# A change to a kernel

A Trainium2 kernel in Tile. Each change is traced through the code before it is run; then its result is given, and at the end why.

## The inputs

From the reference program:

~~~python
kernel_name = 'mk_conv_attn_hybrid_d4_conv_nchw96_3f3673'
~~~

The reference program's inputs, by name, type and shape:

~~~text
x: float32 [4, 96, 64, 64]
L0_conv_Win: float32 [192, 96]
L0_conv_conv_w: float32 [192, 1, 3, 3]
L0_conv_conv_b: float32 [192]
L0_conv_sel_w: float32 [4, 38, 192]
L0_conv_dt_w: float32 [4, 192, 6]
L0_conv_dt_b: float32 [4, 192]
L0_conv_A_logs: float32 [768, 16]
L0_conv_Ds: float32 [768]
L0_conv_ln_g: float32 [192]
L0_conv_ln_b: float32 [192]
L0_conv_Wout: float32 [96, 192]
L1_conv_w1: float32 [576, 96]
L1_conv_g1: float32 [576]
L1_conv_b1: float32 [576]
L1_conv_m1: float32 [576]
L1_conv_v1: float32 [576]
L1_conv_wd: float32 [576, 1, 3, 3]
L1_conv_gd: float32 [576]
L1_conv_bd: float32 [576]
L1_conv_md: float32 [576]
L1_conv_vd: float32 [576]
L1_conv_w2: float32 [96, 576]
L1_conv_g2: float32 [96]
L1_conv_b2: float32 [96]
L1_conv_m2: float32 [96]
L1_conv_v2: float32 [96]
L2_attn_w1: float32 [192, 96]
L2_attn_bn1_gamma: float32 [192]
L2_attn_bn1_beta: float32 [192]
L2_attn_bn1_mean: float32 [192]
L2_attn_bn1_var: float32 [192]
L2_attn_r: float32 [192, 192]
L2_attn_i: float32 [192, 192]
L2_attn_rb: float32 [192]
L2_attn_ib: float32 [192]
L2_attn_w2: float32 [96, 192]
L2_attn_bn2_gamma: float32 [96]
L2_attn_bn2_beta: float32 [96]
L2_attn_bn2_mean: float32 [96]
L2_attn_bn2_var: float32 [96]
L2_ffn_W1: float32 [384, 96]
L2_ffn_b1: float32 [384]
L2_ffn_W2: float32 [96, 384]
L2_ffn_b2: float32 [96]
L3_attn_Wqkv: float32 [96, 288]
L3_attn_bqkv: float32 [288]
L3_attn_Wff: float32 [96, 96]
L3_attn_bff: float32 [96]
L3_ffn_W1: float32 [384, 96]
L3_ffn_b1: float32 [384]
L3_ffn_W2: float32 [96, 384]
L3_ffn_b2: float32 [96]
~~~

## The kernel

This version passes the check below. Parts that the changes do not touch are left out, as marked.

~~~python
from contextlib import ExitStack
import numpy as np
import concourse.bass as bass
import concourse.tile as tile
from concourse import mybir
from concourse._compat import with_exitstack
F32 = mybir.dt.float32
F16 = mybir.dt.float16
F8 = mybir.dt.float8e5
AF = mybir.ActivationFunctionType
ALU = mybir.AluOpType
AX = mybir.AxisListType
PSUM = bass.MemoryType.PSUM
B, C, H, W = 4, 96, 64, 64
L = H * W
K, NS, R, DI = 4, 16, 6, 192
NE = R + 2 * NS
HID, NT1 = 576, 5
FF = 4 * C
CH = 512
NCH = L // CH
# ... lines 22 to 32 stand in the diff
COLS = [
    ("convb_a", 1), ("convb_b", 1), ("ds_a", 4), ("ds_b", 4), ("one", 1),
    ("lng_a", 1), ("lng_b", 1), ("lnb_a", 1), ("lnb_b", 1),
    ("gd", 5), ("bd", 5), ("md", 5), ("vd", 5),
    ("g2", 1), ("b2", 1), ("m2", 1), ("v2", 1),
    ("bn2_g", 1), ("bn2_b", 1), ("bn2_m", 1), ("bn2_v", 1),
    ("f2_b1", 3), ("f2_b2", 1), ("f3_b1", 3), ("f3_b2", 1), ("bff", 1),
]
PREP = [("alog", 96), ("wd", 6 * NG)]
ROWS = [
    ("convw", 9 * DI), ("g1", HID), ("b1", HID), ("m1", HID), ("v1", HID), ("g2", C), ("v2", C),
    ("bn1_g", DI), ("bn1_b", DI), ("bn1_m", DI), ("bn1_v", DI), ("bn2_g", C), ("bn2_v", C),
# ... lines 45 to 51 stand in the diff
    at, out = 0, {}
    for name, n in fields:
        out[name] = slice(at, at + n)
        at += n
    return out, at
COL, NCOL = _offsets(COLS)
PRE, NPRE = _offsets(PREP)
ROW, NROW = _offsets(ROWS)
CS, NCS = _offsets(CST)
@with_exitstack
def hybrid_kernel(ctx: ExitStack, tc: tile.TileContext, a: dict):
    nc = tc.nc
    mm = nc.tensor.matmul
    act = nc.scalar.activation
    load = nc.sync.dma_start
    store = nc.sync.dma_start
    pool = lambda name, bufs=1, **kw: ctx.enter_context(tc.tile_pool(name=name, bufs=bufs, **kw))
    small = pool("small")
# ... lines 70 to 84 stand in the diff
    cols = small.tile([128, NCOL], F32, name="cols")
    cst = small.tile([128, NCS], F32, name="cst")
    def const(name, rows=slice(0, 128)):
        return cst[rows, CS[name]]
    def col(name, i=0, rows=slice(0, 128)):
        at = COL[name].start + i
        return cols[rows, at : at + 1]
    def load_row(out, name):
        load(out, a["rows"][:, ROW[name]].partition_broadcast(out.shape[0]))
        return out
    def rsqrt(out, var):
        act(out, var, AF.Ln, bias=eps[: out.shape[0]])
        act(out, out, AF.Exp, scale=-0.5)
# ... lines 98 to 102 left out
    sp = pool("scan", bufs=2)
    bp = pool("beside", bufs=2)
    xp = small.tile([128, H + 2, W + 2], F32, name="xp")
    nc.gpsimd.memset(xp, 0.0)
    nc.gpsimd.memset(xp[C : C + 1], 1.0)
    xn = xp[:, 1 : H + 1, 1 : W + 1]
    def xn_rows(c, rows=128):
# ... lines 110 to 121 stand in the diff
        for i in range(sets):
            t = dram1.tile(shape, F32, name=f"{name}{i}")
            if zero is not None:
# ... lines 125 to 141 stand in the diff
        return t.rearrange("p (a b) -> p a b", a=RPC)
    def view(t, o, c):
# ... lines 144 to 149 stand in the diff
    aneg = small.tile([128, 96], F32, name="aneg")
    ds_a = small.tile([128, 1], F32, name="ds_a")
    ds_b = small.tile([64, 1], F32, name="ds_b")
    w1 = small.tile([128, HID], F32, name="w1")
    w2 = small.tile([128, NT1 + 1, C], F32, name="w2")
    wkv = small.tile([128, 2 * C], F32, name="wkv")
    wq = small.tile([C, C + 1], F32, name="wq")
    wff = small.tile([C, C], F32, name="wff")
    wa1 = small.tile([128, DI], F32, name="wa1")
    wa2 = small.tile([128, 2, C], F32, name="wa2")
    wout_bias = small.tile([C, 1], F32, name="wout_bias")
    wc_a = small.tile([128, C], F32, name="wc_a")
    wc_b = small.tile([128, C], F32, name="wc_b")
    rdid = small.tile([128, DI], F32, name="rdid")
    rib = small.tile([128, DI], F32, name="rib")
    m2 = small.tile([128, C], F32, name="m2")
    sd, td = (small.tile([128, NT1], F32, name=n) for n in ("sd", "td"))
    t2, ta2 = (small.tile([C, 1], F32, name=n) for n in ("t2", "ta2"))
    diags = dram1.tile([128, 6 * NG, 32], F32, name="diags")
    ffn = [(small.tile([128, FF], F8, name=f"w1q{n}"), small.tile([128, 3, C], F8, name=f"w2q{n}"),
            small.tile([128, 4], F32, name=f"bq{n}")) for n in range(2)]
    def side_by_side(*stages):
        stages = list(stages)
        while stages:
            for s in list(stages):
                did = next(s, None)
                if did is None:
# ... lines 177 to 179 left out
    def scratch(t):
        at = 0
        def take(parts, *shape):
            nonlocal at
            n = int(np.prod(shape))
            at += n
            out = t[:parts, at - n : at]
            return out if len(shape) == 1 else out.rearrange("p (a b) -> p a b", b=shape[1])
        return take
    def first_weights():
        take = scratch(big("weights"))
        win = take(128, DI)
        load(win, a["win_t"])
# ... lines 193 to 199 stand in the diff
        act(aneg, pre[:, PRE["alog"]], AF.Exp)
        nc.vector.tensor_scalar(aneg, aneg, -1.0, None, ALU.mult)
        nc.vector.reduce_sum(ds_a, cols[:, COL["ds_a"]], axis=AX.X)
        nc.vector.reduce_sum(ds_b, cols[:64, COL["ds_b"]], axis=AX.X)
    def later_weights():
        for t, n in ((w1, "w1_t"), (w2, "w2_t"), (wkv, "wkv"), (wq, "wq_t"), (wff, "wff"), (wa2, "wa2_t")):
            load(t, a[n])
        take = scratch(big("weights"))
        wo_a, wo_b = take(128, C), take(64, C)
        load(wo_a, a["wout_t"][0:128])
        load(wo_b, a["wout_t"][128:DI])
        p = bank()
        mm(p[:C, 0:1], lhsT=wo_a, rhs=col("lnb_a"), start=True, stop=False)
        mm(p[:C, 0:1], lhsT=wo_b, rhs=col("lnb_b", rows=slice(0, 64)), start=False, stop=True)
        nc.vector.tensor_copy(wout_bias, p[:C, 0:1])
        nc.vector.tensor_scalar(wo_a, wo_a, col("lng_a"), None, ALU.mult)
        nc.vector.tensor_scalar(wo_b, wo_b, col("lng_b", rows=slice(0, 64)), None, ALU.mult)
        for wc, lo in ((wc_a, 0), (wc_b, 128)):
            p = bank()
            mm(p[:, :C], lhsT=const("cen_a")[:, lo : lo + 128], rhs=wo_a, start=True, stop=False)
# ... lines 220 to 237 left out
        for part in range(3):
            n = 2 * NG
            dg = take(128, n, 32)
            at = PRE["wd"].start + n * part
# ... lines 242 to 263 left out
        for at in (0, 1):
            load(rib[64 * at : 64 * at + 1], a["rib"][at : at + 1])
            nc.vector.tensor_scalar(rib[64 * at : 64 * at + 1], rib[64 * at : 64 * at + 1], 64.0, None, ALU.mult)
        yield 3.0
        for n, (wq1, wq2, bq) in zip(("f2", "f3"), ffn):
            w1f, w2f = take(128, FF), take(128, 3, C)
            b8 = bp.tile([128, 4], F8, name="b8", bufs=1)
            load(w1f, a[f"{n}_w1_t"])
            load(w2f, a[f"{n}_w2_t"])
            nc.vector.tensor_copy(wq1, w1f, saturate=False)
            nc.vector.tensor_copy(wq2, w2f, saturate=False)
            at = COL[f"{n}_b1"].start
            nc.vector.tensor_copy(b8, cols[:, at : at + 4], saturate=False)
            nc.vector.tensor_copy(bq, b8)
            yield 2.0
        nc.vector.memset(m2, 0.0)
    def group_norm(b):
        def chunks():
            for c in range(NCH):
                t = tmp("x")[:C]
                load(t, a["x"][b][:, chunk(c)])
                yield c, t
# ... lines 286 to 293 stand in the diff
            nc.vector.bn_stats(st[:, c, :], t)
# ... lines 295 to 302 stand in the diff
        nc.vector.tensor_copy(gm[:, 0:1], p[:C, 0:1])
        nc.vector.tensor_sub(gm[:, 1:2], mv[:, 0:1], gm[:, 0:1])
        nc.vector.scalar_tensor_tensor(gm[:, 1:2], gm[:, 1:2], gm[:, 1:2], mv[:, 1:2], ALU.mult, ALU.add)
        p = bank()
        mm(p[:C, 0:1], lhsT=grp, rhs=gm[:, 1:2], start=True, stop=True)
        rsqrt(gm[:, 2:3], p[:C, 0:1])
        nc.vector.scalar_tensor_tensor(gm[:, 3:4], gm[:, 0:1], -1.0, gm[:, 2:3], ALU.mult, ALU.mult)
        for c, t in again:
            act(xp[:C, 1 + c * RPC : 1 + (c + 1) * RPC, 1 : W + 1], split(t),
                AF.Identity, scale=gm[:, 2:3], bias=gm[:, 3:4])
            yield 1.2
    def input_conv(u, c):
        ua, ub = u
        pa, pb = (bank(), bank()), bank()
        for t in range(9):
            dy, dx = divmod(t, 3)
            rhs = [xp[:, e * RPC + dy : e * RPC + dy + RPC, dx : dx + W] for e in (c, c + 1)]
# ... lines 320 to 324 left out
        for e in (0, 1):
            cs = chunk(c + e)
            act(ua[:, cs], pa[e], AF.Identity, bias=col("convb_a"))
            for dup in (0, 64):
                act(ub[dup : dup + 64, cs], pb[64 * e : 64 * e + 64], AF.Identity,
                    bias=col("convb_b", rows=slice(64 * e, 64 * e + 64)))
        with tc.high_priority():
            cs = slice(c * CH, (c + 2) * CH)
            act(ua[:, cs], ua[:, cs], AF.Silu)
            last = act(ub[:, cs], ub[:, cs], AF.Silu)
            with tc.issue_after(last.ins):
                nc.scalar.preload_act_table_set("natural_log_exp_and_others")
    def scan_inputs(b, u, o, c):
# ... lines 338 to 340 left out
        mm(p, lhsT=sel[:, o, 0, :], rhs=view(ua, o, c), start=True, stop=False)
        mm(p, lhsT=sel[:, o, 1, :], rhs=view(ub, o, c), start=False, stop=True)
        xd = tmp("xd")
        act(xd, p, AF.Identity, bias=col("one"))
# ... lines 345 to 347 left out
        for part in range(3):
            p = bank()
            if part < 2:
                mm(p, lhsT=dtw[:, o + 2 * part, 0:128], rhs=xd, start=True, stop=True)
                at = [(slice(0, 128), o + 2 * part, slice(0, 128))]
            else:
                for e in (0, 1):
                    mm(p[64 * e : 64 * e + 64], lhsT=dtw[:, o + 2 * e, 128:DI], rhs=xd, start=True, stop=True)
                at = [(slice(64 * e, 64 * e + 64), o + 2 * e, slice(128, DI)) for e in (0, 1)]
            z = tmp("z")
            act(z, p, AF.Abs)
            act(z, z, AF.Exp, scale=-1.0)
            act(z, z, AF.Ln, bias=1.0)
            yield 1.2
            nc.vector.scalar_tensor_tensor(p, p, 0.0, z, ALU.max, ALU.add)
            g = tmp("g")
            nc.vector.tensor_mul(split(g), split(p), view(ub if part == 2 else ua, o, c))
            nc.scalar.copy(z, p)
            yield 1.2
            for rows, k, ch in at:
                store(d_delta[k][i][c][ch], z[rows])
                store(d_du[k][i][c][ch], g[rows])
    def skip_term(b, u, c):
        for t, lo, d in ((u[0], 0, ds_a), (u[1], 128, ds_b)):
# ... lines 372 to 405 stand in the diff
        before = None
        for at, (k, n, c) in enumerate(steps):
            scanned[b] = at
            nxt = fresh(at + 1) if at + 1 < len(steps) else None
            if nxt is not None:
                if need is not None:
                    need(at + 1)
                load_states(nxt, 0)
# ... lines 414 to 452 stand in the diff
                                beside.pop(0)
# ... lines 454 to 470 stand in the diff
    def turn(b):
# ... lines 472 to 504 stand in the diff
            mm(p, lhsT=const("cen_a")[:, lo : lo + 128], rhs=y[0], start=True, stop=False)
            mm(p, lhsT=const("cen_b")[:, lo : lo + 128], rhs=y[1], start=False, stop=True)
            s = tmp("sq")
            act(s, p, AF.Square)
            q.append(s)
            yield 2.0
        v = bank()
        mm(v[:C], lhsT=const("mean_a"), rhs=q[0], start=True, stop=False)
        mm(v[:C], lhsT=const("mean_b"), rhs=q[1], start=False, stop=True)
        r = tmp("r")
        rsqrt(r[:C], v[:C])
        po = bank()
# ... lines 517 to 532 stand in the diff
        slot = 0
        def hidden(xin, g):
            nonlocal slot
            p = bank()
# ... lines 537 to 548 stand in the diff
            yield 3.6
            for q, groups in enumerate(quads):
                coming = list(quads[q + 1]) if q + 1 < len(quads) else []
                here, ready = ready, []
                for out in ((0, 1) if len(groups) == 4 else (0,)):
                    where = [(i, out) for i in range(4)] if len(groups) == 4 else [(i, o) for o in (0, 1) for i in (0, 1)]
                    for _ in range(2):
                        if coming:
                            ready.append(hidden(xin, coming.pop(0)))
                    p = bank()
                    for dx in range(3):
# ... lines 560 to 566 stand in the diff
            o = [tmp("o"), tmp("o")]
            for out in (0, 1):
                po = bank()
                for q in range(NQ):
                    mm(po[:C], lhsT=w2[:, q, :], rhs=h2[2 * q + out], start=q == 0, stop=False)
                mm(po[:C], lhsT=w2[:, NQ + out, :], rhs=h2[2 * NQ], start=False, stop=True)
                yield 4.4
                for half in (0, 1):
                    nc.vector.scalar_tensor_tensor(
                        o[half].rearrange("p (r o w) -> p r o w", o=2, w=W)[:C, :, out, :],
                        split(po[:C])[:, 4 * half : 4 * half + 4, :], t2,
                        xin[:C, 8 * half + 1 + out : 8 * half + 8 + out : 2, 1 : W + 1], ALU.add, ALU.add,
                    )
            for half in (0, 1):
                store(d_x2[im][:C, chunk(2 * c + half)], o[half][:C])
                yield from layer_norm(o[half][:C], xn_rows(2 * c + half, C), C)
        def outputs(first, last):
            for c in range(first, last - 1, -1):
                yield from scan_output(b, c)
        yield from outputs(7, 5)
        for c in (3, 2, 1, 0):
            yield from side_by_side(rows(c), outputs(2 * c - 2, max(2 * c - 3, 0)) if c > 0 else iter(()))
    def layer_norm(x, out, rows=128):
        p = bank()
        mm(p, lhsT=const("cen", slice(0, x.shape[0])), rhs=x, start=True, stop=True)
        r = tmp("r")
        act(r, p, AF.Square)
        yield 1.2
        v = bank()
        mm(v, lhsT=const("mean"), rhs=r, start=True, stop=True)
        rsqrt(r, v)
        yield 1.2
        if out.dtype == F8:
            nc.vector.tensor_tensor(out, r, p, ALU.mult, saturate=False)
        else:
            nc.vector.tensor_mul(out, split(r[:rows]), split(p[:rows]))
# ... lines 603 to 609 stand in the diff
            mm(p, lhsT=wq1[:, m * 128 : (m + 1) * 128], rhs=xq, start=True, stop=True)
# ... lines 611 to 617 stand in the diff
            mm(p[:C], lhsT=wq2[:, m, :], rhs=hq[:, m, :], start=m == 0, stop=m == 2)
# ... lines 619 to 629 stand in the diff
        tok = xn.rearrange("p a b -> p b a")
        for hh in range(2):
            hs = slice(hh * C, (hh + 1) * C)
            d = big("d").rearrange("p (h n) -> p h n", h=C)
            for g in range(16):
                p = bank()
                for e in range(4):
                    for s in (0, 64):
                        mm(p[s : s + 64, e * C : (e + 1) * C], lhsT=tok[:, g * 4 + e, :], rhs=wa1[:, hs],
                           start=True, stop=True)
                yield 1.5
                nc.vector.scalar_tensor_tensor(
                    d[:, :, g * 4 : g * 4 + 4].rearrange("p h n -> p n h"),
                    p[:, : 4 * C].rearrange("p (n h) -> p n h", n=4), 0.0,
                    rdid[:, hs].unsqueeze(1).to_broadcast([128, 4, C]), ALU.max, ALU.mult,
                )
                if g == 0:
                    for at in (0, 64):
                        one = d[at : at + 1, :, 0]
                        nc.vector.tensor_add(one, one, rib[at : at + 1, hs])
# ... lines 650 to 660 left out
            for g in range(16):
# ... lines 662 to 667 left out
                act(f[:, :, g * 4 : g * 4 + 4].rearrange("p h k -> p k h"),
                    p[:, : 4 * C].rearrange("p (k h) -> p k h", k=4), AF.Relu)
            v = big("v").rearrange("p (n h) -> p n h", n=64)
            for g in range(C // 8):
                p = bank()
                for e in range(8):
                    for s in (0, 64):
                        mm(p[s : s + 64, e * 64 : (e + 1) * 64], lhsT=f[:, g * 8 + e, :],
                           rhs=const("r2")[:, s : s + 64], start=True, stop=True)
                yield 2.0
                nc.scalar.copy(v[:, :, g * 8 : g * 8 + 8].rearrange("p n h -> p h n"),
                               p.rearrange("p (h n) -> p h n", h=8))
            yf = big("y")[:, :L]
            y = yf.rearrange("p (a b) -> p a b", a=64)
            load(yf[C:], a["zeros"][: 128 - C])
            for g in range(8):
                tab = tmp("tab").rearrange("p (a b) -> p a b", a=8)
                load(tab, a["gtab"][:, g * 8 : g * 8 + 8, :])
                p = bank()
                for e in range(8):
                    mm(p[:C, e * 64 : (e + 1) * 64], lhsT=v[:, g * 8 + e, :], rhs=tab[:, e, :], start=True, stop=True)
# ... lines 689 to 725 stand in the diff
                nc.vector.tensor_add(vk, vk, pg[:C, :C])
        yield from spectral(b, layer_2_ffn_and_keys)
        nc.vector.tensor_mul(vk, vk, const("mask", slice(0, C)))
        p = bank()
        mm(p[:C, :C], lhsT=vk, rhs=wff, start=True, stop=True)
        m1 = bp.tile([C, C], F32, name="m1", bufs=1)
        nc.vector.tensor_copy(m1, p[:C, :C])
        p = bank()
        mm(p[: C + 1, :C], lhsT=wq, rhs=m1, start=True, stop=True)
        nc.vector.tensor_copy(m2[: C + 1], p[: C + 1, :C])
# ... lines 736 to 745 stand in the diff
        yield from group_norm(b)
        u = big("ua")[:, :L], big("ub")[:, :L]
        for c in range(0, NCH, 2):
            yield from input_conv(u, c)
            for e in (c, c + 1):
                yield from skip_term(b, u, e)
                yield from scan_inputs(b, u, 0, e)
                traced[0] += 1
        for c in range(NCH):
            yield from scan_inputs(b, u, 1, c)
            traced[0] += 1
    def tail(b):
        yield from turn(b)
        yield from conv_block(b)
    def run(stage):
        for _ in stage:
            pass
    traced = [0]
    first = front(0, traced)
    def need(n):
        while traced[0] < min(n + 1 if n < 2 * NCH else 2 * NCH, 2 * NCH):
            next(first, None)
    for b in range(B):
        if b == 0:
            beside = [(first, REST_WORK, TILES // 2), (later_weights(), PREP_WORK, TILES // 16),
                      (front(1, [0]), FRONT_WORK, 7 * TILES // 16)]
        else:
            tiles = TILES if b + 1 < B else 3 * TILES // 4
            total = MIDDLE_WORK + LAYERS_WORK + (FRONT_WORK if b + 1 < B else 0.0)
            share = lambda work: (work, work / total * tiles)
            beside = [(turn(b - 1), *share(20.0))]
            if b + 1 < B:
                beside.append((front(b + 1, [0]), *share(FRONT_WORK)))
            beside += [(conv_block(b - 1), *share(MIDDLE_WORK)), (layers_2_and_3(b - 1), *share(LAYERS_WORK))]
            if b + 1 == B:
# ... lines 781 to 788 stand in the diff
def _constants():
    f = np.float32
    i64 = np.arange(64)
    def pack(fields, width, values):
        out = np.zeros((128, width), f)
# ... lines 794 to 797 left out
    cen = np.eye(DI) - 1.0 / DI
    th = 2 * np.pi * np.outer(i64, i64) / 64
    c, s = np.cos(th), np.sin(th)
    r1 = np.block([[c, -s], [s, c]])
    r2 = np.block([[c, s], [-s, c]])
    padded = np.zeros((128, H + 2, W + 2), f)
# ... lines 804 to 810 stand in the diff
        "cen": np.pad(np.eye(C) - 1.0 / C, (0, 128 - C)), "mean": np.pad(np.full((C, C), 1.0 / C), (0, 128 - C)),
        "r1": r1, "r2": r2, "mask": np.kron(np.eye(6), np.full((16, 16), 0.25)),
    })
    phi = 2 * np.pi * (i64[:, None, None] * i64[None, :, None] / 4096 + i64[:, None, None] * i64[None, None, :] / 64)
    c, s = np.cos(phi) / 64, np.sin(phi) / 64
    etab = np.concatenate([np.concatenate([c, -s], 2), np.concatenate([s, c], 2)], 0)
    gtab = np.concatenate([c, -s], 0)
    return {"cst": cst, "etab": etab.astype(f), "gtab": gtab.astype(f), "zeros": np.zeros((64, L), f), "padded": padded}
def _layout(v):
    def column(x):
        x = np.asarray(x)
        x = x.reshape(x.shape[0], -1)
        return np.pad(x, ((0, 128 - x.shape[0]), (0, 0)))
    def tiles(x, n):
        x = np.asarray(x)
        x = np.pad(x, [(0, n * 128 - x.shape[0])] + [(0, 0)] * (x.ndim - 1))
        return np.moveaxis(x.reshape(n, 128, *x.shape[1:]), 0, 1)
    def rows128(x, first=0):
        return np.pad(x, [(first, 128 - first - x.shape[0])] + [(0, 0)] * (x.ndim - 1))
    l0 = {k[8:]: np.asarray(x) for k, x in v.items() if k.startswith("L0_conv_")}
# ... lines 831 to 835 left out
    ds = l0["Ds"].reshape(K, DI).T
    one = np.zeros(128, np.float32)
    one[[38, 102]] = 1.0
    wd = np.zeros((4, 32, NG, 2, 3), np.float32)
    for o in (0, 1):
        wd[o : o + 3, :, :, o] = l1["wd"].reshape(NG, 32, 3, 3).transpose(2, 1, 0, 3)
    w2 = tiles(l1["w2"].T, NT1)
    cols = {
        "convb_a": l0["conv_b"][:128], "convb_b": np.tile(l0["conv_b"][128:], 2), "one": one,
# ... lines 845 to 851 stand in the diff
    }
    for n in ("gd", "bd", "md", "vd"):
        cols[n] = np.concatenate([tiles(l1[n], NT1)[:, :NQ], np.tile(l1[n][128 * NQ :], 2)[:, None]], 1)
    for n in ("g2", "b2", "m2", "v2"):
        cols[n] = l1[n]
    for n, w in ff.items():
        cols[f"{n}_b1"] = tiles(w["b1"], 3)
        cols[f"{n}_b2"] = w["b2"]
    rows = {
        "convw": l0["conv_w"].reshape(DI, 9).T, "g1": l1["g1"], "b1": l1["b1"], "m1": l1["m1"], "v1": l1["v1"], "g2": l1["g2"], "v2": l1["v2"],
        "bn1_g": l2["bn1_gamma"], "bn1_b": l2["bn1_beta"], "bn1_m": l2["bn1_mean"], "bn1_v": l2["bn1_var"],
# ... lines 863 to 869 stand in the diff
    for k in range(K):
        at = 64 * (k // 2)
        sel[:, k % 2, 0, at : at + NE] = selw[:128, k]
        sel[:64, k % 2, 1, at : at + NE] = selw[128:, k]
        dtw[at + 2 * NS : at + NE + 1, k] = dt[:, k]
    wqkv, bqkv = l3["Wqkv"], l3["bqkv"]
    out = {
        "x": np.asarray(v["x"]).reshape(B, C, L),
        "cols": np.concatenate([column(cols[n]) for n, _ in COLS], 1),
        "pre": np.concatenate([column(cols[n]) for n, _ in PREP], 1),
        "rows": np.concatenate([np.asarray(rows[n]).reshape(1, -1) for n, _ in ROWS], 1),
        "win_t": rows128(l0["Win"].T),
        "sel": sel, "dtw": dtw,
        "wout_t": l0["Wout"].T,
        "w1_t": rows128(l1["w1"].T), "w2_t": np.concatenate([w2, np.roll(w2[:, NQ:], 64, 0)], 1),
        "wa1_t": l2["w1"].T, "wa2_t": rows128(l2["w2"].T.reshape(2, C, C).transpose(1, 0, 2)),
        "rib": np.stack([l2["rb"], l2["ib"]]),
# ... lines 887 to 909 left out
~~~

## The check

Each version is built for the chip and then run in the instruction-level simulator with its race detector on. The run must end, and the outputs must be finite and agree with the reference within bounds. A version can fail by a data race, a semaphore race, a deadlock, NaN or inf, wrong values, a read of memory that it has not written, or a refusal by the build. The simulator fills memory that was never written with NaN and refuses most reads of bytes that still belong to an earlier tile. Tile gives a tile its slot at its first write; tiles of one tag take their slots in the order in which the code first writes them, while other ready work may be reordered; a deadlock over slots is found when the kernel is built.

## Change 1, to the kernel above

~~~diff
--- before.py
+++ after.py
@@ -22,11 +22,11 @@
 RPC = CH // W
 NTOK = L // 128
 NI, NJ = DI // 32, NS // 4
-POOL_C = (1, 3, 6, 8, 10, 13, 15, 18, 20, 22)
 ROWB = 256
 TILES = K * NCH * NI * NJ
-SCAN = {"rep_d": 6, "rep_g": 6, "rep_B": 5, "rep_C": 5, "db": 3, "hs": 2, "hc": 7, "yt": 2}
-TMP = 11
+SCAN = {"rep_d": 3, "rep_g": 3, "rep_BC": 5, "db": 3, "hs": 2, "hc": 4}
+POOL_C = (1, 3, 6, 8, 10)
+TMP = 10
 KORDER = (0, 1, 3, 2)
 FRONT_WORK, REST_WORK, PREP_WORK, MIDDLE_WORK, LAYERS_WORK = 320.0, 260.0, 30.0, 410.0, 460.0
 NQ, NG, NPAIR = 4, HID // 32, H // 2
@@ -45,7 +45,7 @@
     ("rd", DI), ("id", DI),
 ]
 CST = [
-    ("ident", 128), ("cen_a", ROWB), ("cen_b", ROWB), ("stack", 32), ("diag", 32), ("grp", C), ("mean_a", C), ("mean_b", C),
+    ("ident", 128), ("two", 128), ("cen_a", ROWB), ("cen_b", ROWB), ("stack", 32), ("diag", 32), ("grp", C), ("mean_a", C), ("mean_b", C),
     ("cen", 128), ("mean", 128), ("r1", 128), ("r2", 128), ("mask", C),
 ]
 def _offsets(fields):
@@ -70,15 +70,22 @@
     psum = pool("psum", space=PSUM)
     dram1 = pool("dram1", space=bass.MemoryType.DRAM)
     dram2 = pool("dram2", bufs=2, space=bass.MemoryType.DRAM)
-    BANKS = {"mm": 3, "da": 2, "h": 2, "y": 1}
-    alone = []
+    BANKS = {"mm": 3, "y": 1}
+    alone, halves = [], []
     def turns(of):
         of.append(of.pop(0))
         return of[-1]
     def bank(tag="mm"):
         if alone and tag == "mm":
             tag = turns(alone)
+        if tag == "da":
+            if not halves:
+                t = bank_pair()
+                halves.extend([t[:, 1], t[:, 0]])
+            return halves.pop()
         return psum.tile([128, CH], F32, name=f"ps_{tag}", tag=tag, bufs=BANKS[tag])
+    def bank_pair():
+        return psum.tile([128, 2, CH], F32, name="ps_da", tag="da", bufs=2)
     tc.keep_in_program_order(nc.scalar.preload_act_table_set("natural_log_exp_and_others"))
     eps = small.tile([128, 1], F32, name="eps")
     nc.gpsimd.memset(eps, 1e-5)
@@ -110,12 +117,14 @@
         return xn[:rows, c * RPC : (c + 1) * RPC, :]
     def big(name):
         return bp.tile([128, 6144], F32, name=name, tag="big", bufs=2)
+    def pair(tag):
+        return sp.tile([128, 2, CH], F32, name=tag, tag=tag, bufs=SCAN[tag])
     spare = []
     def tmp(name):
         if alone:
             tag = turns(spare)
             if tag in SCAN:
-                return sp.tile([128, CH], F32, name=name, tag=tag, bufs=SCAN[tag])
+                return pair(tag)[:, 0]
         return bp.tile([128, CH], F32, name=name, tag="tmp", bufs=TMP)
     def images(name, shape, zero=None, sets=2):
         out = []
@@ -125,17 +134,14 @@
                 zero(t)
             out.append(t)
         return out
-    def zero_rows(t):
-        store(t[C:], a["zeros"][: 128 - C])
     d_delta = [images(f"delta{k}_", [NCH, DI, CH]) for k in range(K)]
     d_du = [images(f"du{k}_", [NCH, DI, CH]) for k in range(K)]
     d_bc = [images(f"bc{k}_", [NCH, 2 * NS, CH]) for k in range(K)]
-    d_y = [images(f"y{o}_", [NCH, DI, CH], sets=3 - o) for o in range(2)]
+    d_y = [images(f"y{k}_", [NCH, DI, CH]) for k in range(K)]
     d_yt = images("yt_", [NCH, DI, CH])
+    d_skip = images("skip_", [NCH, DI, CH], sets=3)
     d_x1 = images("x1_", [128, H + 2, W + 2], lambda t: store(t, a["padded"]))
-    d_x2 = images("x2_", [128, L], zero_rows)
-    d_x3 = images("x3_", [128, L], zero_rows)
-    d_x4 = images("x4_", [128, L], zero_rows)
+    d_x2, d_half, d_x4 = (images(n, [C, L]) for n in ("x2_", "half_", "x4_"))
     def chunk(c):
         return slice(c * CH, (c + 1) * CH)
     def split(t):
@@ -144,6 +150,7 @@
         if o == 0:
             return split(t[:, chunk(c)])
         return t.rearrange("p (h w) -> p w h", h=H)[:, c * RPC : (c + 1) * RPC, :]
+    ident16 = small.tile([C, C], F16, name="ident16")
     sel = small.tile([128, 2, 2, 128], F32, name="sel")
     dtw = small.tile([128, K, DI], F32, name="dtw")
     taps = small.tile([128, 9, DI], F32, name="taps")
@@ -193,7 +200,9 @@
         load_row(taps.rearrange("p t d -> p (t d)"), "convw")
         load(sel, a["sel"])
         load(dtw, a["dtw"])
-        load(cst, a["cst"])
+        load(cst[:, : CS["grp"].start], a["cst"][:, : CS["grp"].start])
+        load(cst[:, CS["grp"].stop :], a["cst"][:, CS["grp"].stop :])
+        nc.vector.tensor_copy(ident16, const("ident", slice(0, C))[:, :C])
         nc.vector.tensor_mul(taps, taps, win.unsqueeze(1).to_broadcast([128, 9, DI]))
         pre = take(128, NPRE)
         load(pre, a["pre"])
@@ -286,8 +295,7 @@
         st = bp.tile([C, NCH, nc.vector.BN_STATS_DIM], F32, name="gn_st", bufs=1)
         again = list(chunks()) if b == 0 else chunks()
         if b == 0:
-            grp = bp.tile([C, C], F32, name="grp", bufs=1)
-            load(grp, a["cst"][:C, CS["grp"]])
+            load(cst[:, CS["grp"]], a["cst"][:, CS["grp"]])
             load(cols, a["cols"])
             first_weights()
         for c, t in again if b == 0 else chunks():
@@ -295,8 +303,7 @@
             yield 1.2
         mv = bp.tile([C, 2], F32, name="gn_mv", bufs=1)
         nc.vector.bn_aggr(mv, st.rearrange("p c s -> p (c s)"))
-        if b > 0:
-            grp = const("grp", slice(0, C))
+        grp = const("grp", slice(0, C))
         gm = bp.tile([C, 4], F32, name="gn_g", bufs=1)
         p = bank()
         mm(p[:C, 0:1], lhsT=grp, rhs=mv[:, 0:1], start=True, stop=True)
@@ -372,34 +379,33 @@
             m = d.shape[0]
             s = tmp("skip")
             act(s[:m], t[:m, chunk(c)], AF.Copy, scale=d)
-            store(d_y[0][b % 3][c][lo : lo + m], s[:m])
+            store(d_skip[b % 3][c][lo : lo + m], s[:m])
             yield 0.7
     scanned = [0] * B
-    PASSES = ((0, 1, 2, 3), (4, 5))
-    def buffer(tag):
-        return sp.tile([128, CH], F32, name=tag, tag=tag, bufs=SCAN[tag])
+    PASSES = ((0, 1), (2,))
     def scan(b, beside, need=None):
         owed = 0.0
         im = b % 2
         steps = [(k, n, NCH - 1 - n if k >= 2 else n) for k in KORDER for n in range(NCH)]
         def load_states(s, j):
             k, _, c = s["step"]
-            for name, at in (("B", 4 * j), ("C", NS + 4 * j)):
-                t = buffer(f"rep_{name}")
-                load(t, d_bc[k][im][c][at : at + 4].unsqueeze(0).to_broadcast([32, 4, CH]))
-                s[name][j] = t
+            t = pair("rep_BC")
+            of = d_bc[k][im][c, 8 * j : 8 * j + 8].rearrange("(s e) l -> s (e l)", e=2)
+            load(t.rearrange("p e l -> p (e l)"), of.unsqueeze(0).to_broadcast([32, 4, 2 * CH]))
+            s["BC"][j] = t
         def load_channels(s, i):
             k, _, c = s["step"]
             for name, of in (("d", d_delta), ("g", d_du)):
-                t = buffer(f"rep_{name}")
-                load(t, of[k][im][c][32 * i : 32 * i + 32].unsqueeze(1).to_broadcast([32, 4, CH]))
+                t = pair(f"rep_{name}")
+                of = of[k][im][c][64 * i : 64 * i + 64].rearrange("(p e) l -> p (e l)", e=2)
+                load(t.rearrange("p e l -> p (e l)"), of.unsqueeze(1).to_broadcast([32, 4, 2 * CH]))
                 s[name][i] = t
         def fresh(at):
-            return {"step": steps[at], "B": {}, "C": {}, "d": {}, "g": {}}
+            return {"step": steps[at], "BC": {}, "d": {}, "g": {}}
         if need is not None:
             need(0)
         cur = fresh(0)
-        for i in range(NI):
+        for i in range(NI // 2):
             load_channels(cur, i)
         for j in range(NJ):
             load_states(cur, j)
@@ -414,39 +420,39 @@
             order = slice(None, None, -1) if k >= 2 else slice(None)
             end = 0 if k >= 2 else CH - 1
             after = sp.tile([128, NI * NJ], F32, name="state") if n < NCH - 1 else None
-            dest = d_y[k % 2][b % (3 - k % 2)][c]
-            t = 0
-            for chans in PASSES:
-                rows = 32 * len(chans)
-                yt = buffer("yt")
-                here = dest[32 * chans[0] : 32 * chans[0] + rows]
-                if k != 1:
-                    load(yt[:rows], here)
+            dest = d_y[k][im][c]
+            u = 0
+            for pairs in PASSES:
+                rows = 64 * len(pairs)
                 y = bank("y")
                 for j in range(NJ):
-                    hcs = []
-                    for i in chans:
-                        pool_c = t in POOL_C
-                        av = (k * NI + i) * NJ + j
-                        da = bank("da")
-                        act(da, cur["d"][i], AF.Exp, scale=aneg[:, av : av + 1])
-                        db = buffer("db")
-                        nc.gpsimd.tensor_mul(db, cur["g"][i], cur["B"][j])
-                        h = buffer("hs") if pool_c else bank("h")
-                        nc.vector.tensor_tensor_scan(
-                            h[:, order], da[:, order], db[:, order],
-                            0.0 if n == 0 else before[:, t : t + 1], ALU.mult, ALU.add,
-                        )
+                    sums = []
+                    for i in pairs:
+                        pool_c = u in POOL_C
+                        av = (k * NI + 2 * i) * NJ + j
+                        da = bank_pair()
+                        for e in (0, 1):
+                            at_a = av + e * NJ
+                            act(da[:, e], cur["d"][i][:, e], AF.Exp, scale=aneg[:, at_a : at_a + 1])
+                        db = pair("db")
+                        both = lambda t: t.unsqueeze(1).to_broadcast([128, 2, CH])
+                        nc.gpsimd.tensor_mul(db, cur["g"][i], both(cur["BC"][j][:, 0]))
+                        h = pair("hs") if pool_c else da
+                        for e in (0, 1):
+                            nc.vector.tensor_tensor_scan(
+                                h[:, e, order], da[:, e, order], db[:, e, order],
+                                0.0 if n == 0 else before[:, 2 * u + e : 2 * u + e + 1], ALU.mult, ALU.add,
+                            )
                         if after is not None:
-                            nc.scalar.copy(after[:, t : t + 1], h[:, end : end + 1])
-                        hc = buffer("hc")
-                        (nc.gpsimd if pool_c else nc.vector).tensor_mul(hc, h, cur["C"][j])
-                        hcs.append((i % 4, hc))
+                            nc.scalar.copy(after[:, 2 * u : 2 * u + 2], h[:, :, end])
+                        hc = pair("hc")
+                        (nc.gpsimd if pool_c else nc.vector).tensor_mul(hc, h, both(cur["BC"][j][:, 1]))
+                        sums += [((2 * i + e) % 4, hc[:, e]) for e in (0, 1)]
                         if nxt is not None and j == NJ - 1:
                             load_channels(nxt, i)
-                        t += 1
+                        u += 1
                         if beside:
-                            owed += beside[0][1] / beside[0][2]
+                            owed += 2.0 * beside[0][1] / beside[0][2]
                         while owed > 0.0 and beside:
                             did = next(beside[0][0], None)
                             if did is None:
@@ -454,17 +460,16 @@
                             else:
                                 owed -= did
                     with ExitStack() as behind, tc.high_priority(1500):
-                        for q, hc in reversed(hcs):
+                        for q, hc in reversed(sums):
                             m = mm(y[32 * q : 32 * q + 32], lhsT=const("stack"), rhs=hc,
                                    start=j == 0, stop=j == NJ - 1)
                             behind.enter_context(tc.issue_after(m.ins))
-                    if nxt is not None and len(chans) == 2 and j < NJ - 1:
+                    if nxt is not None and len(pairs) == 1 and j < NJ - 1:
                         load_states(nxt, j + 1)
-                if k == 1:
-                    nc.scalar.copy(yt[:rows], y[:rows])
-                else:
-                    nc.vector.tensor_add(yt[:rows], yt[:rows], y[:rows])
-                store(here, yt[:rows])
+                yt = sp.tile([128, CH], F32, name="yt")
+                nc.scalar.copy(yt[:rows], y[:rows])
+                for m, i in enumerate(pairs):
+                    store(dest[64 * i : 64 * i + 64].rearrange("(p e) l -> e p l", e=2), yt[64 * m : 64 * m + 64])
             before = after
             cur = nxt
         scanned[b] = len(steps)
@@ -472,33 +477,55 @@
         im = b % 2
         while scanned[b] < 3 * NCH:
             yield 2.0
-        parts = [(big("ya")[:, :L], 0, 128), (big("yb")[:64, :L], 128, 64)]
-        for t, lo, rows in parts:
-            load(t.rearrange("p (c l) -> p c l", c=NCH), d_y[1][im][:, lo : lo + rows, :].rearrange("c p l -> p c l"))
+        parts = [big("ya"), big("yb")]
+        for t, k in zip(parts, (1, 3)):
+            load(t[:, :L].rearrange("p (c l) -> p c l", c=NCH), d_y[k][im][:, :128, :].rearrange("c p l -> p c l"))
+        for half, t in enumerate(parts):
+            for at, k in ((0, 1), (64, 3)):
+                load(t[at : at + 64, L:].rearrange("p (c l) -> p c l", c=NCH // 2),
+                     d_y[k][im][NCH // 2 * half : NCH // 2 * half + NCH // 2, 128:, :].rearrange("c p l -> p c l"))
+        by_row = lambda t, c: t.rearrange("p (w h) -> p h w", h=H)[:, c * RPC : (c + 1) * RPC, :]
         for c in reversed(range(NCH)):
-            for t, lo, rows in parts:
-                p = bank()[:rows]
-                mm(split(p), lhsT=const("ident", slice(0, rows))[:, :rows],
-                   rhs=t.rearrange("p (w h) -> p h w", h=H)[:, c * RPC : (c + 1) * RPC, :], start=True, stop=True)
-                s = tmp("yrow")[:rows]
-                nc.scalar.copy(s, p)
-                yield 1.2
-                store(d_yt[im][c][lo : lo + rows], s)
+            p = bank()
+            for n, t in enumerate(parts):
+                mm(split(p), lhsT=const("ident"), rhs=by_row(t[:, :L], c), start=n == 0, stop=n == 1)
+            s = tmp("yrow")
+            nc.scalar.copy(s, p)
+            yield 2.0
+            store(d_yt[im][c][:128], s)
+            p = bank()[:64]
+            for half, t in enumerate(parts):
+                mm(split(p)[:, :, 32 * half : 32 * half + 32], lhsT=const("two")[:, :64], rhs=by_row(t[:, L:], c),
+                   start=True, stop=True)
+            s = tmp("yrow")[:64]
+            nc.scalar.copy(s, p)
+            yield 1.2
+            store(d_yt[im][c][128:], s)
     def scan_output(b, c):
         im = b % 2
         while scanned[b] < 4 * NCH - c:
             yield 2.0
+        parts = [of[c] for of in (d_skip[b % 3], d_yt[im], d_y[0][im], d_y[2][im])]
         y = []
-        for lo, rows in ((0, 128), (128, 64)):
-            p = bank()
-            for n, of in enumerate((d_yt[im], d_y[0][b % 3])):
-                s = tmp("ypart")[:rows]
-                load(s, of[c][lo : lo + rows])
-                mm(p, lhsT=const("ident", slice(0, rows)), rhs=s, start=n == 0, stop=n == 1)
-            s = tmp("yrow")
-            nc.scalar.copy(s, p)
-            y.append(s)
-            yield 2.0
+        p = bank()
+        for n, of in enumerate(parts):
+            s = tmp("ypart")
+            load(s, of[:128])
+            mm(p, lhsT=const("ident"), rhs=s, start=n == 0, stop=n == 3)
+        s = tmp("yrow")
+        nc.scalar.copy(s, p)
+        y.append(s)
+        yield 3.6
+        p = bank()
+        for n in (0, 2):
+            s = tmp("ypart")
+            for e in (0, 1):
+                load(s[64 * e : 64 * e + 64], parts[n + e][128:])
+            mm(p, lhsT=const("two"), rhs=s, start=n == 0, stop=n == 2)
+        s = tmp("yrow")
+        nc.scalar.copy(s, p)
+        y.append(s)
+        yield 2.0
         q = []
         for lo in (0, 128):
             p = bank()
@@ -517,16 +544,18 @@
         mm(po[:C], lhsT=wc_a, rhs=y[0], start=True, stop=False)
         mm(po[:C], lhsT=wc_b, rhs=y[1], start=False, stop=True)
         yield 4.0
-        nc.vector.tensor_mul(r[:C], r[:C], po[:C])
         x = tmp("xc")
         load(x[:C], a["x"][b][:, chunk(c)])
-        nc.vector.scalar_tensor_tensor(x[:C], r[:C], wout_bias, x[:C], ALU.add, ALU.add)
+        nc.vector.tensor_mul(po[:C], r[:C], po[:C])
+        nc.vector.scalar_tensor_tensor(x[:C], po[:C], wout_bias, x[:C], ALU.add, ALU.add)
         store(d_x1[im][:C, 1 + c * RPC : 1 + (c + 1) * RPC, 1 : W + 1], split(x[:C]))
     def conv_block(b):
         im = b % 2
-        wd = big("wd")[:, : 6 * NG * 32].rearrange("p (g o x m) -> p g o x m", g=NG, o=2, x=3)
+        held = big("wd")
+        wd = held[:, : 6 * NG * 32].rearrange("p (g o x m) -> p g o x m", g=NG, o=2, x=3)
         load(wd.rearrange("p g o x m -> p (g o x) m"), diags)
-        ring = big("h1")[:, : 11 * 8 * (W + 2)].rearrange("p (s r w) -> p s r w", s=11, r=8)
+        hidden_and_h2 = big("h1")
+        ring = hidden_and_h2[:, : 8 * 8 * (W + 2)].rearrange("p (s r w) -> p s r w", s=8, r=8)
         for edge in (0, W + 1):
             nc.vector.memset(ring[:, :, :, edge : edge + 1], 0.0)
         quads = [list(range(q, min(q + 4, NG))) for q in range(0, NG, 4)]
@@ -537,12 +566,13 @@
             for r in range(4):
                 mm(p[32 * r : 32 * r + 32], lhsT=w1[:, 32 * g : 32 * g + 32], rhs=xin[:, r : r + 15 : 2, 1 : W + 1],
                    start=True, stop=True)
-            h = ring[:, slot % 11]
+            h = ring[:, slot % 8]
             slot += 1
             act(h[:, :, 1 : W + 1], split(p), AF.Relu)
             return h
         def rows(c):
-            xin = bp.tile([128, 18, W + 2], F32, name="xin")
+            at = 6 * NG * 32 + c % 2 * 18 * (W + 2)
+            xin = held[:, at : at + 18 * (W + 2)].rearrange("p (r w) -> p r w", r=18)
             load(xin, d_x1[im][:, 16 * c : 16 * c + 18, :])
             h2 = []
             ready = [hidden(xin, g) for g in quads[0]]
@@ -560,7 +590,8 @@
                         for n, (i, o) in enumerate(where):
                             mm(p[32 * n : 32 * n + 32], lhsT=wd[:, groups[i], o, dx, :], rhs=here[i][:, :, dx : dx + W],
                                start=dx == 0, stop=dx == 2)
-                    h = tmp("h2")
+                    at = 8 * 8 * (W + 2) + len(h2) // 3 * CH
+                    h = tmp("h2") if len(h2) % 3 else hidden_and_h2[:, at : at + CH]
                     act(h, p, AF.Relu, bias=td[:, q : q + 1], scale=sd[:, q : q + 1])
                     h2.append(h)
                     yield 4.4
@@ -603,7 +634,7 @@
     def feed_forward(x, weights):
         wq1, wq2, bq = weights
         xq = bp.tile([128, CH], F8, name="xq")
-        yield from layer_norm(x, xq)
+        yield from layer_norm(x[:C], xq)
         hq = bp.tile([128, 3, CH], F8, name="hq", bufs=1)
         for m in range(3):
             p = bank()
@@ -611,7 +642,7 @@
             acc = bp.tile([128, CH], F16, name="acc16")
             nc.scalar.copy(acc, p)
             yield 1.2
-            nc.vector.tensor_scalar(acc, acc, bq[:, m : m + 1], 0.0, ALU.add, ALU.max)
+            act(acc, acc, AF.Relu, bias=bq[:, m : m + 1])
             nc.scalar.activation(hq[:, m, :], acc, AF.Copy, saturate=False)
         p = bank()
         for m in range(3):
@@ -619,11 +650,15 @@
         acc = bp.tile([128, CH], F16, name="acc16")
         nc.scalar.copy(acc[:C], p[:C])
         yield 1.2
-        nc.vector.tensor_scalar(acc[:C], acc[:C], bq[:C, 3:4], None, ALU.add)
-        nc.vector.tensor_add(x[:C], x[:C], acc[:C])
+        act(acc[:C], acc[:C], AF.Identity, bias=bq[:C, 3:4])
+        p = bank()
+        mm(p[:C], lhsT=ident16, rhs=acc[:C], start=True, stop=False)
+        mm(p[:C], lhsT=const("ident", slice(0, C))[:, :C], rhs=x[:C], start=False, stop=True)
+        nc.scalar.copy(x[:C], p[:C])
+        yield 1.4
     def load_x(src, c):
         x = tmp("xc")
-        load(x, src[:, chunk(c)])
+        load(x[:C], src[:C, chunk(c)])
         return x
     def spectral(b, then):
         im = b % 2
@@ -689,37 +724,35 @@
                 yield 2.0
                 nc.scalar.copy(y[:C, :, g * 8 : g * 8 + 8].rearrange("p a b -> p b a"),
                                p[:C].rearrange("p (b a) -> p b a", b=8))
-            for c in range(NCH):
-                x = load_x(d_x2[im] if hh == 0 else d_x3[im], c)
-                p = bank()
-                mm(p[:C], lhsT=wa2[:, hh, :], rhs=yf[:, chunk(c)], start=True, stop=True)
-                yield 1.2
-                nc.vector.scalar_tensor_tensor(x[:C], p[:C], ta2 if hh == 0 else 0.0, x[:C], ALU.add, ALU.add)
-                if hh == 0:
-                    store(d_x3[im][:C, chunk(c)], x[:C])
-                else:
-                    yield from then(c, x)
+            if hh == 0:
+                store(d_half[im][:, :], yf[:C])
+        for c in range(NCH):
+            x, first = load_x(d_x2[im], c), load_x(d_half[im], c)
+            p = bank()
+            mm(p[:C], lhsT=wa2[:C, 0, :], rhs=first[:C], start=True, stop=False)
+            mm(p[:C], lhsT=wa2[:, 1, :], rhs=yf[:, chunk(c)], start=False, stop=False)
+            mm(p[:C], lhsT=const("ident", slice(0, C))[:, :C], rhs=x[:C], start=False, stop=True)
+            act(x[:C], p[:C], AF.Identity, bias=ta2)
+            yield 2.6
+            yield from then(c, x)
     def layers_2_and_3(b):
         im = b % 2
         vk = bp.tile([C, C], F32, name="vk", bufs=1)
         def layer_2_ffn_and_keys(c, x):
             yield from feed_forward(x, ffn[0])
             store(d_x4[im][:C, chunk(c)], x[:C])
-            yield from layer_norm(x, xn_rows(c, C), C)
-            kvs = []
-            for t in range(CH // 128):
+            yield from layer_norm(x[:C], xn_rows(c, C), C)
+            pg = bank()
+            last = CH // 128 - 1
+            for t in range(last + 1):
                 at = c * RPC + t * 2
                 p = bank()
                 for e in (0, 1):
                     mm(p[64 * e : 64 * e + 64, : 2 * C], lhsT=xn[:, at + e, :], rhs=wkv, start=True, stop=True)
-                kv = bp.tile([128, 2 * C], F32, name="kv", bufs=4)
+                kv = bp.tile([128, 2 * C], F32, name="kv", bufs=2)
                 nc.scalar.copy(kv, p[:, : 2 * C])
-                kvs.append(kv)
                 yield 1.0
-            pg = bank()
-            for t, kv in enumerate(kvs):
-                mm(pg[:C, :C], lhsT=kv[:, C : 2 * C], rhs=kv[:, :C], start=t == 0, stop=t == len(kvs) - 1)
-            yield 1.0
+                mm(pg[:C, :C], lhsT=kv[:, C : 2 * C], rhs=kv[:, :C], start=t == 0, stop=t == last)
             if c == 0:
                 nc.vector.tensor_copy(vk, pg[:C, :C])
             else:
@@ -736,10 +769,9 @@
         for c in range(NCH):
             x = load_x(d_x4[im], c)
             p = bank()
-            mm(p[:C], lhsT=m2, rhs=xn_rows(c), start=True, stop=True)
-            nc.vector.scalar_tensor_tensor(
-                x[:C], p[:C], col("bff", rows=slice(0, C)), x[:C], ALU.add, ALU.add
-            )
+            mm(p[:C], lhsT=m2, rhs=xn_rows(c), start=True, stop=False)
+            mm(p[:C], lhsT=const("ident", slice(0, C))[:, :C], rhs=x[:C], start=False, stop=True)
+            act(x[:C], p[:C], AF.Identity, bias=col("bff", rows=slice(0, C)))
             yield from feed_forward(x, ffn[1])
             store(a["out"][b][:, chunk(c)], x[:C])
     def front(b, traced):
@@ -781,8 +813,8 @@
                 beside.append((tail(b), MIDDLE_WORK, TILES // 4))
         scan(b, beside, need if b == 0 else None)
         if b + 1 == B:
-            alone += ["mm", "da", "mm", "h", "mm", "da", "h", "y"]
-            spare += ["tmp", "rep_d", "rep_g", "tmp", "rep_B", "rep_C", "hc"]
+            alone += ["mm", "da", "da", "mm", "mm", "da", "da", "y"]
+            spare += ["tmp", "rep_d", "tmp", "rep_BC", "tmp", "hc"]
         for stage in beside:
             run(stage[0])
     run(layers_2_and_3(B - 1))
@@ -804,7 +836,7 @@
     padded[C, 1:-1, 1:-1] = 1.0
     wide = np.pad(cen, ((0, 0), (0, ROWB - DI)))
     cst = pack(CS, NCS, {
-        "ident": np.eye(128), "cen_a": wide[:128], "cen_b": wide[128:],
+        "ident": np.eye(128), "two": np.tile(np.eye(64, 128), (2, 1)), "cen_a": wide[:128], "cen_b": wide[128:],
         "stack": np.repeat(np.eye(32), 4, 0), "diag": np.tile(np.eye(32), (4, 1)),
         "grp": np.kron(np.eye(32), np.full((3, 3), 1.0 / 3.0)),
         "mean_a": np.full((128, C), 1.0 / DI), "mean_b": np.full((64, C), 1.0 / DI),
@@ -845,7 +877,7 @@
         "ds_a": ds[:128], "ds_b": ds[128:],
         "lng_a": l0["ln_g"][:128], "lng_b": l0["ln_g"][128:],
         "lnb_a": l0["ln_b"][:128], "lnb_b": l0["ln_b"][128:],
-        "alog": l0["A_logs"].reshape(K, NI, 32, NJ, 4).transpose(2, 4, 0, 1, 3).reshape(128, 96),
+        "alog": l0["A_logs"].reshape(K, NI // 2, 32, 2, NJ, 4).transpose(2, 5, 0, 1, 3, 4).reshape(128, 96),
         "wd": wd.reshape(128, -1),
         "bn2_g": l2["bn2_gamma"], "bn2_b": l2["bn2_beta"], "bn2_m": l2["bn2_mean"], "bn2_v": l2["bn2_var"],
         "bff": l3["bff"],
@@ -863,7 +895,9 @@
         "bn2_g": l2["bn2_gamma"], "bn2_v": l2["bn2_var"],
         "rd": np.diagonal(l2["r"]), "id": np.diagonal(l2["i"]),
     }
-    selw = np.roll(l0["sel_w"], -R, 1).transpose(2, 0, 1)
+    selw = np.roll(l0["sel_w"], -R, 1)
+    selw[:, : 2 * NS] = selw[:, : 2 * NS].reshape(K, 2, NS, -1).swapaxes(1, 2).reshape(K, 2 * NS, -1)
+    selw = selw.transpose(2, 0, 1)
     dt = np.concatenate([l0["dt_w"].transpose(2, 0, 1), l0["dt_b"][None]], 0)
     sel = np.zeros((128, 2, 2, 128), np.float32)
     dtw = np.zeros((128, K, DI), np.float32)
~~~

### Trace

1. Hunks in order.
   - Constants: SCAN now counts pair tiles, POOL_C has 5 entries, TMP is 10; CST gains "two".
   - PSUM: "mm" 3, "y" 1, "da" 2 double-bank tiles; `bank("da")` hands out halves.
   - `pair`, `tmp`: scan tags become [128, 2, CH].
   - DRAM: `d_y` per k with 2 sets, `d_skip` with 3, `d_half`; `d_x2` and `d_x4` have C rows; `d_x3` goes.
   - `ident16` added; `cst` loaded in three parts; `grp` read from `cst`.
   - Scan: channel pairs, B/C interleaved, the scan in place in PSUM, no read-modify of `d_y`.
   - `turn`, `scan_output`: sums over k move to TensorE.
   - `conv_block`: ring 8, `xin` inside `held`, three h2 inside the ring's tile.
   - `feed_forward`, `spectral`, last layer: bias on ScalarE, residual adds on TensorE; keys: `pg` is summed inside the loop and kv has 2 bufs.
   - Host: `alog`, `selw`, "two".

2. Space. PSUM is 3 + 2·2 + 1 = 8 banks, which is all of them. For SBUF, 36 scan tiles of 2048 B become 20 of 4096 B (+8192) and `yt` adds 4096. TMP gives back 2048, `xin` 2·1188·4 = 9504, kv 1536 and grp 384. "two" adds 512 and `ident16` 192. The net is −480 B, so the total shrinks.

3. Are the constants written before they are read? For b = 0 `load(cst[:, CS["grp"]], ...)` precedes `first_weights`, whose two loads cover columns before grp.start and after grp.stop. Every column is covered. `ident16` is copied after the first of these. `two = np.tile(np.eye(64, 128), (2, 1))` is [128, 128], the width of its field.

4. Do channels match A? The load takes rows 64i + 2p + e to partition 4p + s, half e. `alog` transposed (2, 5, 0, 1, 3, 4) puts (p, s) on rows and ((k·3 + i)·2 + e)·4 + j on columns. The code reads (k·6 + 2i)·4 + j + e·4. For k=3, i=2, e=1, j=3 both give 95.

5. B and C: `reshape(K, 2, NS, -1).swapaxes(1, 2)` gives row 2n + e. Its second reshape must copy, so the overlapping assignment is safe. `8 * j : 8 * j + 8` with "(s e)" gives n = 4j + s, with half 0 as B and half 1 as C. The dt rows after 32 are untouched.

6. Scan instructions. With `h = da`, `tensor_tensor_scan` reads one PSUM operand (da) and an SBUF `db`, and writes the same addresses in fp32. The PSUM page allows one PSUM tensor input. The following multiply takes h from PSUM and BC from SBUF. GpSimd does that multiply only when `pool_c`, and then h is `pair("hs")` in SBUF; `db` is SBUF too. No GpSimd access to PSUM appears.

7. State columns: u runs 0..7 in pass (0, 1) and 8..11 in pass (2,), so 2u + e ends at 23 of 24. `before` uses the same numbering.

8. Sums: `(2 * i + e) % 4` gives quadrants 0..3 in pass 0 and 0, 1 in pass 1, each started once at j = 0. `yt` row 64m + 32e + p is stored by "(p e) l -> e p l" to channel 64i + 2p + e. Pass 1 reads only 64 rows, exactly those written.

9. Could scan slots lock? rep_d holds 3; the next step's i is loaded after the current i's j = 3 use, in order 0, 1, 2. rep_BC has 5: four current plus the next's j = 0. In pass 1 `load_states(nxt, j + 1)` follows the last use of state j, so next 1 takes current 0's slot. hc needs two pairs per j in pass 0 out of 4. A da pair is released within its own unit: by the state copy and the multiply when h is da, by the scans when `pool_c`. No cycle.

10. `d_y` and waits. KORDER (0, 1, 3, 2) makes index 24 k = 2, c = 7. `scanned[b] < 4 * NCH - c` waits for 25 there, so that chunk is stored. At 24 `turn` finds k = 1 and 3 traced. Skip set b % 3 survives front(b+1).

11. `turn`. Columns L: hold 2048 = 4 chunks, i.e. 32 values of w, for k = 1 on rows 0..63 and k = 3 on rows 64..127. The view for c is [128, 8, 32] and matches `split(p)[:, :, 32 * half ...]`. The second `start=True` in that bank clears written-bits; does it hurt the first half? The PSUM page says only bits are cleared, not data, and the first group is already finished. "two"[:, :64] adds both k.

12. `scan_output`: four parts through identity; the tails two by two through "two". Its columns 64..127 are zero, so y[1] rows 64..127 are finite zeros for the next matmuls. The in-place multiply into `po[:C]` has one PSUM input and fp32 output.

13. `conv_block` bounds. xin: 3456 + 1188 + 1188 = 5832 ≤ 6144. Ring 8·528 = 4224, plus three h2 = 5760. Nine h2 arise; lengths 0, 3, 6 use the ring tile, the others six tmp. Does a ring of 8 suffice? `here` holds 4 and `ready` at most 4, so the ninth hidden write falls on a group already consumed.

14. Slots of tmp. Six h2 plus y0, y1, q0, q1 make exactly 10. Then `o` wants two. Its first write waits for the out = 0 matmuls, which need only a bank and free two h2 slots, and the v matmuls can free q. That closes. In the `alone` phase the scan tags come up once in 6 calls; rows(1) with output 0 makes 6 + 12 = 18 calls, three on rep_d, which has 3. If the tail lagged more, a longer mix would occur; how far it gets by then is set by the owed work and cannot be fixed exactly from the print.

15. Halves in `alone`: the first "da" finds `halves` empty, and each cycle has two adjacent couples, so couples stay aligned. Pair three is written eight calls after pair one. The longest-held bank, `pg`, spans five calls. The single y bank also returns after eight. In ordinary mode `pg` takes one of three mm banks and each p is freed by its kv copy before the product reads kv.

16. Partially filled x. `load_x` fills C rows only. Who reads rows beyond? `layer_norm(x[:C], ...)` uses `const("cen", slice(0, 96))`, whose zero-padded columns give p rows 96..127 equal to 0; every other reader slices [:C]. xq is therefore written and finite on 128 rows.

17. `feed_forward`: fp16 identity with fp16 acc, then fp32 identity with fp32 x, both into fp32 PSUM, start then stop. ScalarE Relu and Identity with bias repeat the old add and max. x is overwritten after the matmul that reads it, ordered by Tile.

18. `spectral`: half 0 goes to `d_half`, and the product with wa2[:C, 0] is added later, with ta2 once. `yf[C:]` is zeroed for half 1. `then` writes xn only after both halves read `tok`. The scaling of wa2 is in left-out lines and its name is unchanged.

19. Weighing. Index maps, quadrants and bounds agree, and no read lacks a writer. The riskiest new access is the in-place PSUM scan shared across a two-bank tile, closed by `h = pair("hs") if pool_c else da` with db in SBUF. The residual risk is a slot deadlock in the `alone` phase, then a builder rule on operands. The forecast is that the version passes.

Verdict before the run: it passes the check (chance of passing: 77 in 100).

### Result

The version passed the check. It also gave the right result on a Trainium2 chip.

## Why change 1 passed

A near version deadlocked:

~~~text
DeadlockException: Deadlock detected!
Tile h2_11582 (needed by I-11583, InstActivation from kernel.py::592) is waiting for a slot of tag 'tmp' of pool 'beside' (bufs=10); all of that tag's slots are held by h2_11098, h2_11188, h2_11245, h2_11302, h2_11367, h2_11461, h2_11532, sq_11556, yrow_11420, yrow_11487.
Tile ps_mm_11653 (needed by I-11654, InstMatmult from kernel.py::538) is waiting for a slot of tag 'mm' of pool 'psum' (bufs=3); all of that tag's slots are held by ps_mm_11569, ps_mm_11609, ps_mm_11614.
[cut]
~~~

From that version to this one (the hunks that bear on the fault; 5 others are left out):

~~~diff
--- before.py
+++ after.py
@@ -554,5 +555,6 @@
         wd = held[:, : 6 * NG * 32].rearrange("p (g o x m) -> p g o x m", g=NG, o=2, x=3)
         load(wd.rearrange("p g o x m -> p (g o x) m"), diags)
-        ring = big("h1")[:, : 11 * 8 * (W + 2)].rearrange("p (s r w) -> p s r w", s=11, r=8)
+        hidden_and_h2 = big("h1")
+        ring = hidden_and_h2[:, : 8 * 8 * (W + 2)].rearrange("p (s r w) -> p s r w", s=8, r=8)
         for edge in (0, W + 1):
             nc.vector.memset(ring[:, :, :, edge : edge + 1], 0.0)
@@ -565,5 +567,5 @@
                 mm(p[32 * r : 32 * r + 32], lhsT=w1[:, 32 * g : 32 * g + 32], rhs=xin[:, r : r + 15 : 2, 1 : W + 1],
                    start=True, stop=True)
-            h = ring[:, slot % 11]
+            h = ring[:, slot % 8]
             slot += 1
             act(h[:, :, 1 : W + 1], split(p), AF.Relu)
@@ -589,5 +591,6 @@
                             mm(p[32 * n : 32 * n + 32], lhsT=wd[:, groups[i], o, dx, :], rhs=here[i][:, :, dx : dx + W],
                                start=dx == 0, stop=dx == 2)
-                    h = tmp("h2")
+                    at = 8 * 8 * (W + 2) + len(h2) // 3 * CH
+                    h = tmp("h2") if len(h2) % 3 else hidden_and_h2[:, at : at + CH]
                     act(h, p, AF.Relu, bias=td[:, q : q + 1], scale=sd[:, q : q + 1])
                     h2.append(h)
~~~

The tightest place is tag `tmp` with `TMP = 10`. In `rows`, nine h2 results live until the `w2` matmuls, while `scan_output` runs beside them and holds two `yrow` and up to two `sq`. The passing code takes a slot only by `h = tmp("h2") if len(h2) % 3 else hidden_and_h2[:, at : at + CH]`: h2 0, 3 and 6 lie in the ring's tile, six take slots, and 6 + 2 + 2 = 10. The two `sq` end at the `v[:C]` matmuls, so the chain moves on.

The near version had `h = tmp("h2")` for all nine. Its message shows seven h2, one `sq` and two `yrow` holding all ten slots while the eighth, h2_11582, waits. None of the seven can go: the `w2` matmuls that read them write bank `po`, and in the order of tag `mm` that bank comes after the banks of the h2 still to be made. The full `mm` tag is part of that stall: the `v[:C]` matmul, which would free the `sq`, waits for a bank, and `ps_mm_11569` is held until the activation that writes h2_11582 has read it.

Room comes from `ring[:, slot % 8]`: 8·8·66 = 4224, plus 3·512 = 5760 of 6144 columns, where eleven ring slots took 5808. Eight suffice, four in `here` and four in `ready`. The deciding rule, that a first write waits while every slot of its tag has pending readers, comes from the check and the message.

The trace in hindsight. The forecast was right. Step 14 decided it, with "Six h2 plus y0, y1, q0, q1 make exactly 10", supported by step 13's bounds for the eight-slot ring.

Step 14 is false in "rows(1) with output 0 makes 6 + 12 = 18 calls". `scan_output` makes 12, but `rows` also calls `tmp` for two `o` and for one `r` in each of two `layer_norm` runs: 6 + 2 + 2 + 12 = 22, so `rep_d` can come up four times.

Step 19 named the in-place scan in PSUM as the riskiest access, while the near run shows the slots were. The pass settles the doubt about slots in the `alone` phase and about operand rules for this build. Step 18 leaned on left-out lines for the scaling of `wa2`.

To carry over. When a change shrinks a tag shared by stages that run side by side, add up the tiles each stage holds until its own closing instruction, and compare the sum with `bufs`.
